# A change to a kernel

A Trainium2 kernel in Tile. Each change is traced through the code before it is run; then its result is given, and at the end why.

## The inputs

The reference program's inputs, by name, type and shape:

~~~text
L0_attn_x: float32 [4, 1024, 256]
L0_attn_W_xproj: float32 [130, 256]
L0_attn_dt_bias: float32 [2]
L0_attn_A_log: float32 [2]
L0_attn_D: float32 [2]
L0_ffn_w1: float32 [256, 1024]
L0_ffn_b1: float32 [1024]
L0_ffn_w2: float32 [1024, 256]
L0_ffn_b2: float32 [256]
L1_attn_Wqkv: float32 [256, 768]
L1_attn_bqkv: float32 [768]
L1_attn_Wout: float32 [256, 256]
L1_attn_bout: float32 [256]
L1_attn_omega: float32 [2, 16, 16, 32]
L1_attn_quad_nodes: float32 [2]
L1_attn_quad_weights: float32 [2]
L1_ffn_router_w: float32 [8, 256]
L1_ffn_expert_bias: float32 [8]
L1_ffn_w1: float32 [8, 512, 256]
L1_ffn_w3: float32 [8, 512, 256]
L1_ffn_w2: float32 [8, 256, 512]
L1_ffn_sw1: float32 [2, 512, 256]
L1_ffn_sw3: float32 [2, 512, 256]
L1_ffn_sw2: float32 [2, 256, 512]
~~~

## The kernel

This version passes the check below.

~~~python
from contextlib import ExitStack
import numpy as np
import concourse.bass as bass
import concourse.tile as tile
from concourse import mybir
from concourse._compat import with_exitstack
from concourse.masks import make_identity, make_lower_triangular, make_upper_triangular
F32 = mybir.dt.float32
AF = mybir.ActivationFunctionType
ALU = mybir.AluOpType
AX = mybir.AxisListType
P = 128
NB, T, D = 4, 1024, 256
TB = 512
NT = TB // P
NBLK = NB * T // TB
KC = D // P
NST, NH1 = 64, 2
HID0 = 1024
NH, HD, NF = 16, 16, 64
NPR = NH // 2
V1 = HD + 1
NE, NSH, HID = 8, 2, 512
LN_EPS = 1e-5
CLIP_LO = float(np.exp(-20.0))
_VEC = {}
_at = 0
for _name, _n in [
    ("dt_bias", NH1), ("A_log", NH1), ("D", NH1), ("b2", D), ("bqkv", 3 * D), ("bout", D), ("rb", NE),
]:
    _VEC[_name] = slice(_at, _at + _n)
    _at += _n
NVEC = _at
NCOL = HID0 // P + 2
ORDER = [0, 2, 1, 3, 4, 6, 5, 7]
@with_exitstack
def two_layers(ctx: ExitStack, tc: tile.TileContext, x, vecs, cols, wx, w1, w2, wqkv, wout, obd, rw, moe, out):
    nc = tc.nc
    const = ctx.enter_context(tc.tile_pool(name="const", bufs=1))
    xp = ctx.enter_context(tc.tile_pool(name="xp", bufs=1))
    xtp = ctx.enter_context(tc.tile_pool(name="xtp", bufs=NBLK + 1))
    sm = ctx.enter_context(tc.tile_pool(name="sm", bufs=2))
    psa = ctx.enter_context(tc.tile_pool(name="psa", bufs=4, space=bass.MemoryType.PSUM))
    psb = ctx.enter_context(tc.tile_pool(name="psb", bufs=2, space=bass.MemoryType.PSUM))
    def bank(name):
        return psa.tile([P, 512], F32, tag="a", name=name)
    def bank2(name):
        return psb.tile([P, 2, 512], F32, tag="b", name=name)
    xv = x.rearrange("b (n c p) d -> (b n) p c d", c=NT, p=P)
    xs = [xp.tile([P, NT, D], F32, tag=f"x{i}", name=f"x{i}") for i in range(NBLK)]
    wx_sb = const.tile([P, KC, 2 + 2 * NST], F32, name="wx_sb")
    vec = const.tile([P, NVEC], F32, name="vec")
    col = const.tile([P, NCOL], F32, name="col")
    wqkv_sb = const.tile([P, KC, 3 * D], F32, name="wqkv_sb")
    wout_sb = const.tile([P, KC, D], F32, name="wout_sb")
    obd_sb = const.tile([P, NPR, P], F32, name="obd_sb")
    rw_sb = const.tile([P, KC, NE], F32, name="rw_sb")
    nc.sync.dma_start(out=xs[0], in_=xv[0])
    nc.sync.dma_start(out=wx_sb, in_=wx)
    nc.sync.dma_start(out=vec, in_=vecs.partition_broadcast(P))
    for i in range(1, NBLK):
        nc.sync.dma_start(out=xs[i], in_=xv[i])
    ident = const.tile([P, P], F32, name="ident")
    make_identity(nc, ident)
    mask_le = const.tile([P, P], F32, name="mask_le")
    make_upper_triangular(nc, mask_le)
    mask_gt = const.tile([P, P], F32, name="mask_gt")
    make_lower_triangular(nc, mask_gt, diag=False)
    ones = const.tile([P, P], F32, name="ones")
    nc.gpsimd.memset(ones, 1.0)
    rev = const.tile([P, NE], F32, name="rev")
    for e in range(NE):
        nc.gpsimd.memset(rev[:, e : e + 1], float(NE - e))
    neg_a = const.tile([P, NH1], F32, name="neg_a")
    nc.scalar.activation(neg_a, vec[:, _VEC["A_log"]], AF.Exp)
    nc.vector.tensor_scalar_mul(neg_a, neg_a, -1.0)
    d_plus = const.tile([P, NH1], F32, name="d_plus")
    nc.vector.tensor_scalar_add(d_plus, vec[:, _VEC["D"]], 1.0)
    def rsqrt(v, shape, tag):
        s = sm.tile(shape, F32, tag=f"{tag}_s", name=f"{tag}_s")
        nc.scalar.activation(s, v, AF.Sqrt)
        r = sm.tile(shape, F32, tag=f"{tag}_r", name=f"{tag}_r")
        nc.vector.reciprocal(r, s)
        nc.vector.tensor_mul(r, r, v)
        nc.vector.tensor_add(s, s, r)
        nc.vector.tensor_scalar_mul(s, s, 0.5)
        nc.vector.reciprocal(r, s)
        return r
    def transposed(i):
        t = xtp.tile([P, KC, TB], F32, tag="xT", name=f"xT{i}")
        for c in range(KC):
            ps = bank(f"ps_t{i}_{c}")
            for j in range(NT):
                nc.tensor.transpose(ps[:, j * P : (j + 1) * P], xs[i][:, j, c * P : (c + 1) * P], ident)
            if c == 0:
                nc.vector.tensor_copy(t[:, c, :], ps)
            else:
                nc.scalar.copy(t[:, c, :], ps)
        return t
    def layernorm(i):
        st = sm.tile([P, NT, 6], F32, tag="ln_st", name=f"ln_st{i}")
        mv = sm.tile([P, NT, 2], F32, tag="ln_mv", name=f"ln_mv{i}")
        v = sm.tile([P, NT], F32, tag="ln_v", name=f"ln_v{i}")
        for j in range(NT):
            nc.vector.bn_stats(st[:, j, :], xs[i][:, j, :])
            nc.vector.bn_aggr(mv[:, j, :], st[:, j, :])
        nc.vector.tensor_scalar_add(v, mv[:, :, 1], LN_EPS)
        r = rsqrt(v, [P, NT], "ln")
        for j in range(NT):
            nc.vector.tensor_scalar(
                xs[i][:, j, :], xs[i][:, j, :], mv[:, j, 0:1], r[:, j : j + 1], ALU.subtract, ALU.mult
            )
    xT = [None] * NBLK
    def ssd_block(i, wk, state):
        xt = transposed(i)
        x_i = xs[i]
        bcT = wk.tile([NST, 2, TB], F32, tag="bcT", name=f"bcT{i}", bufs=2)
        for s in range(2):
            ps = bank(f"ps_bc{i}_{s}")
            for k in range(KC):
                nc.tensor.matmul(
                    ps[:NST, :],
                    wx_sb[:, k, NH1 + s * NST : NH1 + (s + 1) * NST],
                    xt[:, k, :],
                    start=(k == 0),
                    stop=(k == KC - 1),
                )
            nc.scalar.copy(bcT[:, s, :], ps[:NST, :])
        ps = bank(f"ps_dtb{i}").rearrange("p (j n) -> p j n", j=NT)
        for j in range(NT):
            for k in range(KC):
                nc.tensor.matmul(
                    ps[:, j, : NH1 + NST],
                    xt[:, k, j * P : (j + 1) * P],
                    wx_sb[:, k, : NH1 + NST],
                    start=(k == 0),
                    stop=(k == KC - 1),
                )
        dtb = wk.tile([P, NT, NH1 + NST], F32, tag="dtb", name=f"dtb{i}", bufs=2)
        nc.scalar.copy(dtb, ps[:, :, : NH1 + NST])
        def small(tag):
            return sm.tile([P, NT, NH1], F32, tag=f"ssd_{tag}", name=f"ssd_{tag}{i}")
        z, e, w, w2, q, dt, a = (small(t) for t in ("z", "e", "w", "w2", "q", "dt", "a"))
        bias = vec[:, _VEC["dt_bias"]].unsqueeze(1).to_broadcast([P, NT, NH1])
        nc.vector.tensor_add(z, dtb[:, :, :NH1], bias)
        nc.vector.scalar_tensor_tensor(e, z, -1.0, z, ALU.mult, ALU.max)
        nc.scalar.activation(e, e, AF.Exp, scale=-1.0)
        nc.vector.tensor_scalar_add(w, e, 2.0)
        nc.vector.reciprocal(w, w)
        nc.vector.tensor_mul(w, w, e)
        nc.vector.tensor_mul(w2, w, w)
        nc.vector.tensor_scalar_mul(q, w2, 1.0 / 17.0)
        for n in (15.0, 13.0, 11.0, 9.0, 7.0, 5.0, 3.0):
            nc.vector.scalar_tensor_tensor(q, q, 1.0 / n, w2, ALU.add, ALU.mult)
        nc.vector.scalar_tensor_tensor(q, q, 1.0, w, ALU.add, ALU.mult)
        nc.vector.tensor_scalar_max(z, z, 0.0)
        nc.vector.scalar_tensor_tensor(dt, q, 2.0, z, ALU.mult, ALU.add)
        nc.vector.tensor_mul(a, dt, neg_a.unsqueeze(1).to_broadcast([P, NT, NH1]))
        ps = bank(f"ps_cum{i}")
        af = a.rearrange("p j h -> p (j h)")
        n8 = NT * NH1
        for s, m in enumerate((mask_le, mask_gt, ones)):
            nc.tensor.matmul(ps[:, s * n8 : (s + 1) * n8], m, af, start=True, stop=True)
        ex = sm.tile([P, 3, NT, NH1], F32, tag="ssd_ex", name=f"ssd_ex{i}")
        nc.scalar.activation(ex.rearrange("p s j h -> p (s j h)"), ps[:, : 3 * n8], AF.Exp)
        dts = small("dts")
        nc.vector.tensor_mul(dts, dt, ex[:, 1])
        for j in range(NT):
            tok = slice(j * P, (j + 1) * P)
            first, last = i % 2 == 0 and j == 0, i % 2 == 1 and j == NT - 1
            ps = bank(f"ps_seg{i}_{j}")
            nc.tensor.matmul(ps[:, :P], bcT[:, 0, tok], bcT[:, 1, tok], start=True, stop=True)
            am = wk.tile([P, NH1, P], F32, tag="am", name=f"am{i}_{j}", bufs=4)
            for h in range(NH1):
                nc.gpsimd.tensor_scalar_mul(am[:, h, :], mask_gt, a[:, j, h : h + 1])
                nc.tensor.matmul(ps[:, (1 + h) * P : (2 + h) * P], am[:, h, :], mask_le, start=True, stop=True)
            sc = wk.tile([P, P], F32, tag="sc", name=f"sc{i}_{j}", bufs=4)
            nc.vector.tensor_mul(sc, ps[:, :P], mask_le)
            dec = wk.tile([P, NH1, P], F32, tag="dec", name=f"dec{i}_{j}", bufs=4)
            nc.scalar.activation(dec.rearrange("p h l -> p (h l)"), ps[:, P : (1 + NH1) * P], AF.Exp)
            wt = wk.tile([P, NH1, P], F32, tag="wt", name=f"wt{i}_{j}", bufs=4)
            for h in range(NH1):
                nc.vector.scalar_tensor_tensor(
                    wt[:, h, :], sc, dt[:, j, h : h + 1], dec[:, h, :], ALU.mult, ALU.mult
                )
            ps_y = bank2(f"ps_y{i}_{j}").rearrange("p s n -> p (s n)")
            for h in range(NH1):
                nc.tensor.matmul(
                    ps_y[:, h * P : (h + 1) * P], wt[:, h, :], x_i[:, j, h * P : (h + 1) * P], start=True, stop=True
                )
            if not first:
                nc.tensor.matmul(
                    ps_y[:, D : 2 * D], bcT[:, 1, tok], state.rearrange("n h p -> n (h p)"), start=True, stop=True
                )
            if not last:
                ps_s = bank(f"ps_s{i}_{j}")
                bs = wk.tile([P, NH1, NST], F32, tag="bs", name=f"bs{i}_{j}", bufs=4)
                for h in range(NH1):
                    nc.gpsimd.tensor_scalar_mul(bs[:, h, :], dtb[:, j, NH1:], dts[:, j, h : h + 1])
                    nc.tensor.matmul(
                        ps_s[:NST, h * P : (h + 1) * P],
                        bs[:, h, :],
                        x_i[:, j, h * P : (h + 1) * P],
                        start=True,
                        stop=True,
                    )
                new = wk.tile([NST, NH1, P], F32, tag="state", name=f"state{i}_{j}", bufs=4)
                if first:
                    nc.vector.tensor_copy(new.rearrange("n h p -> n (h p)"), ps_s[:NST, :D])
                else:
                    for h in range(NH1):
                        nc.vector.scalar_tensor_tensor(
                            new[:, h, :],
                            state[:, h, :],
                            ex[:NST, 2, j, h : h + 1],
                            ps_s[:NST, h * P : (h + 1) * P],
                            ALU.mult,
                            ALU.add,
                        )
                state = new
            for h in range(NH1):
                xh = x_i[:, j, h * P : (h + 1) * P]
                nc.vector.scalar_tensor_tensor(
                    xh, xh, d_plus[:, h : h + 1], ps_y[:, h * P : (h + 1) * P], ALU.mult, ALU.add
                )
                if not first:
                    nc.vector.scalar_tensor_tensor(
                        xh, ps_y[:, D + h * P : D + (h + 1) * P], ex[:, 0, j, h : h + 1], xh, ALU.mult, ALU.add
                    )
        layernorm(i)
        xT[i] = transposed(i)
        return state
    def ffn_block(i, wk, w1_sb, w2_sb):
        hT = wk.tile([P, HID0 // P, TB], F32, tag="hT", name=f"hT{i}", bufs=2)
        for m in range(HID0 // P):
            ps = bank(f"ps_h{i}_{m}")
            for k in range(KC):
                nc.tensor.matmul(
                    ps, w1_sb[:, k, m * P : (m + 1) * P], xT[i][:, k, :], start=(k == 0), stop=(k == KC - 1)
                )
            nc.scalar.activation(hT[:, m, :], ps, AF.Gelu, bias=col[:, m : m + 1])
        b2 = vec[:, _VEC["b2"]].unsqueeze(1).to_broadcast([P, NT, D])
        nc.gpsimd.tensor_add(xs[i], xs[i], b2)
        for jj in range(NT // 2):
            ps = bank2(f"ps_f{i}_{jj}")
            for s in range(2):
                j = 2 * jj + s
                for m in range(HID0 // P):
                    nc.tensor.matmul(
                        ps[:, s, :D],
                        hT[:, m, j * P : (j + 1) * P],
                        w2_sb[:, m, :],
                        start=(m == 0),
                        stop=(m == HID0 // P - 1),
                    )
            nc.vector.tensor_add(xs[i][:, 2 * jj : 2 * jj + 2, :], ps[:, :, :D], xs[i][:, 2 * jj : 2 * jj + 2, :])
        layernorm(i)
        xT[i] = transposed(i)
    def attn_block(i, wk, kv, fscale, fcap, fbias, csq):
        qk = wk.tile([P, NT, 2 * D], F32, tag="qk", name=f"qk{i}", bufs=2)
        sq = wk.tile([P, NT, 2 * D], F32, tag="qkT", name=f"sq{i}", bufs=1)
        v1 = wk.tile([P, NT, NH * V1], F32, tag="v1", name=f"v1{i}", bufs=2)
        v1h = v1.rearrange("p j (h e) -> p j h e", e=V1)
        nc.gpsimd.memset(v1h[:, :, :, HD : HD + 1], 1.0)
        bq = vec[:, _VEC["bqkv"]]
        for j in range(NT):
            tok = slice(j * P, (j + 1) * P)
            ps = bank2(f"ps_qkv{i}_{j}")
            for s, c0, n in ((0, 0, 2 * D), (1, 2 * D, D)):
                for k in range(KC):
                    nc.tensor.matmul(
                        ps[:, s, :n],
                        xT[i][:, k, tok],
                        wqkv_sb[:, k, c0 : c0 + n],
                        start=(k == 0),
                        stop=(k == KC - 1),
                    )
            nc.vector.tensor_add(qk[:, j, :], ps[:, 0, :], bq[:, : 2 * D])
            nc.vector.tensor_add(
                v1h[:, j, :, :HD],
                ps[:, 1, :D].rearrange("p (h e) -> p h e", e=HD),
                bq[:, 2 * D :].rearrange("p (h e) -> p h e", e=HD),
            )
            nc.gpsimd.tensor_mul(sq[:, j, :], qk[:, j, :], qk[:, j, :])
        ss = sm.tile([P, NT * 2 * NH], F32, tag="ss", name=f"ss{i}")
        nc.vector.tensor_reduce(ss, sq.rearrange("p j (h e) -> p (j h) e", e=HD), AX.X, ALU.add)
        nc.vector.tensor_scalar_max(ss, ss, 1e-24)
        rn = rsqrt(ss, [P, NT * 2 * NH], "qkn")
        qkh = qk.rearrange("p j (h e) -> p (j h) e", e=HD)
        nc.vector.tensor_mul(qkh, qkh, rn.unsqueeze(2).to_broadcast([P, NT * 2 * NH, HD]))
        qkT = wk.tile([P, 4, TB], F32, tag="qkT", name=f"qkT{i}", bufs=1)
        for c in range(4):
            ps = bank(f"ps_qkT{i}_{c}")
            for j in range(NT):
                nc.tensor.transpose(ps[:, j * P : (j + 1) * P], qk[:, j, c * P : (c + 1) * P], ident)
            if c % 2 == 0:
                nc.vector.tensor_copy(qkT[:, c, :], ps)
            else:
                nc.scalar.copy(qkT[:, c, :], ps)
        qf, kf = [], []
        for f in range(NPR):
            for s, fts in ((1, kf), (0, qf)):
                ps = bank(f"ps_p{i}_{f}_{s}")
                nc.tensor.matmul(ps, obd_sb[:, f, :], qkT[:, 2 * s + f // 4, :], start=True, stop=True)
                ft = wk.tile([P, TB], F32, tag="qkf", name=f"{'qk'[s]}f{i}_{f}", bufs=26)
                fts.append(ft)
                nc.vector.tensor_scalar(ft, ps, fscale, fcap, ALU.mult, ALU.min)
                nc.scalar.activation(ft, ft, AF.Exp, bias=fbias)
                if s == 0:
                    nc.vector.tensor_scalar(ft, ft, CLIP_LO, csq, ALU.max, ALU.mult)
                else:
                    nc.vector.tensor_scalar_max(ft, ft, CLIP_LO)
        bout = vec[:, _VEC["bout"]].unsqueeze(1).to_broadcast([P, NT, D])
        nc.gpsimd.tensor_add(xs[i], xs[i], bout)
        for j in range(NT):
            tok = slice(j * P, (j + 1) * P)
            first, last = i % 2 == 0 and j == 0, i % 2 == 1 and j == NT - 1
            sc = []
            for g in range(2):
                ps = bank2(f"ps_sc{i}_{j}_{g}")
                for r in range(4):
                    f = 4 * g + r
                    for s in range(2):
                        rows = slice(s * NF, (s + 1) * NF)
                        nc.tensor.matmul(
                            ps[:, s, r * P : (r + 1) * P], kf[f][rows, tok], qf[f][rows, tok], start=True, stop=True
                        )
                t = wk.tile([P, 8, P], F32, tag="sc", name=f"sc{i}_{j}_{g}", bufs=3)
                nc.vector.tensor_mul(
                    t,
                    ps.rearrange("p s (r t) -> p (s r) t", t=P),
                    mask_le.unsqueeze(1).to_broadcast([P, 8, P]),
                )
                sc.append(t)
            ps_o = bank(f"ps_o{i}_{j}")
            for f in range(NPR):
                c0 = 2 * f * V1
                if not first:
                    nc.tensor.matmul(
                        ps_o[:, c0 : c0 + 2 * V1], qf[f][:, tok], kv[:, f, :], start=True, stop=False
                    )
                for s in range(2):
                    c1 = c0 + s * V1
                    nc.tensor.matmul(
                        ps_o[:, c1 : c1 + V1],
                        sc[f // 4][:, 4 * s + f % 4, :],
                        v1[:, j, c1 : c1 + V1],
                        start=first,
                        stop=first or s == 1,
                    )
            if not last:
                ps_k = bank2(f"ps_k{i}_{j}")
                for f in range(NPR):
                    nc.tensor.transpose(ps_k[:, f // 4, (f % 4) * P : (f % 4 + 1) * P], kf[f][:, tok], ident)
                kt = wk.tile([P, NPR, P], F32, tag="kt", name=f"kt{i}_{j}", bufs=2)
                nc.scalar.copy(kt.rearrange("p f n -> p (f n)"), ps_k.rearrange("p s n -> p (s n)"))
                ps_v = bank(f"ps_v{i}_{j}")[:, : NPR * 2 * V1].rearrange("p (f n) -> p f n", f=NPR)
                for f in range(NPR):
                    nc.tensor.matmul(
                        ps_v[:, f, :], kt[:, f, :], v1[:, j, 2 * f * V1 : 2 * (f + 1) * V1], start=True, stop=True
                    )
                for s in range(2):
                    rows, cs = slice(s * NF, (s + 1) * NF), slice(s * V1, (s + 1) * V1)
                    if first:
                        nc.vector.tensor_copy(kv[rows, :, cs], ps_v[rows, :, cs])
                    else:
                        nc.vector.tensor_add(kv[rows, :, cs], kv[rows, :, cs], ps_v[rows, :, cs])
            oh = ps_o[:, : NH * V1].rearrange("p (h e) -> p h e", e=V1)
            den = sm.tile([P, NH], F32, tag="den", name=f"den{i}_{j}")
            nc.vector.tensor_scalar_max(den.unsqueeze(2), oh[:, :, HD : HD + 1], 1e-6)
            nc.vector.reciprocal(den, den)
            o = wk.tile([P, D], F32, tag="o", name=f"o{i}_{j}", bufs=2)
            nc.vector.tensor_mul(
                o.rearrange("p (h e) -> p h e", e=HD), oh[:, :, :HD], den.unsqueeze(2).to_broadcast([P, NH, HD])
            )
            ps = bank(f"ps_oT{i}_{j}")
            for c in range(KC):
                nc.tensor.transpose(ps[:, c * P : (c + 1) * P], o[:, c * P : (c + 1) * P], ident)
            oT = wk.tile([P, KC, P], F32, tag="oT", name=f"oT{i}_{j}", bufs=2)
            nc.scalar.copy(oT.rearrange("p c t -> p (c t)"), ps[:, :D])
            ps = bank(f"ps_w{i}_{j}")
            for c in range(KC):
                nc.tensor.matmul(ps[:, :D], oT[:, c, :], wout_sb[:, c, :], start=(c == 0), stop=(c == KC - 1))
            nc.vector.tensor_add(xs[i][:, j, :], ps[:, :D], xs[i][:, j, :])
        layernorm(i)
        xT[i] = transposed(i)
    def router(i):
        shape = [P, NT, NE]
        def small(tag, width=NE):
            return sm.tile([P, NT, width], F32, tag=f"rt_{tag}", name=f"rt_{tag}{i}")
        ps = bank(f"ps_r{i}")[:, : NT * NE].rearrange("p (j e) -> p j e", e=NE)
        for j in range(NT):
            for k in range(KC):
                nc.tensor.matmul(
                    ps[:, j, :], xT[i][:, k, j * P : (j + 1) * P], rw_sb[:, k, :], start=(k == 0), stop=(k == KC - 1)
                )
        lg = small("lg")
        nc.vector.tensor_add(lg, ps, vec[:, _VEC["rb"]].unsqueeze(1).to_broadcast(shape))
        revb = rev.unsqueeze(1).to_broadcast(shape)
        tops, hots = [], []
        for n in range(2):
            m, eq, pos = small(f"m{n}", 1), small(f"eq{n}"), small(f"pos{n}", 1)
            nc.vector.tensor_reduce(m, lg, AX.X, ALU.max)
            nc.vector.tensor_tensor(eq, lg, m.to_broadcast(shape), ALU.is_equal)
            nc.vector.tensor_mul(eq, eq, revb)
            nc.vector.tensor_reduce(pos, eq, AX.X, ALU.max)
            nc.vector.tensor_tensor(eq, eq, pos.to_broadcast(shape), ALU.is_equal)
            if n == 0:
                nc.vector.scalar_tensor_tensor(lg, eq, -3.0e38, lg, ALU.mult, ALU.add)
            tops.append(m)
            hots.append(eq)
        e, r = small("e", 1), small("r", 1)
        nc.vector.tensor_sub(e, tops[1], tops[0])
        nc.scalar.activation(e, e, AF.Exp)
        nc.vector.tensor_scalar_add(r, e, 1.0)
        nc.vector.reciprocal(r, r)
        nc.vector.tensor_mul(e, e, r)
        cw = sm.tile(shape, F32, tag=f"cw{i}", name=f"cw{i}", bufs=1)
        nc.vector.tensor_mul(cw, hots[0], r.to_broadcast(shape))
        nc.vector.tensor_mul(hots[1], hots[1], e.to_broadcast(shape))
        nc.vector.tensor_add(cw, cw, hots[1])
        return cw
    def expert_block(i, n, w, wk, cw):
        gT = wk.tile([P, HID // P, TB], F32, tag="gT", name=f"gT{n}_{i}", bufs=3)
        for m in range(HID // P):
            ps = bank2(f"ps_g{n}_{i}_{m}")
            for s in range(2):
                for k in range(KC):
                    nc.tensor.matmul(
                        ps[:, s, :],
                        w[:, 2 * s + k, m * P : (m + 1) * P],
                        xT[i][:, k, :],
                        start=(k == 0),
                        stop=(k == KC - 1),
                    )
            sl = wk.tile([P, TB], F32, tag="sl", name=f"sl{n}_{i}_{m}", bufs=3)
            nc.scalar.activation(sl, ps[:, 0, :], AF.Silu)
            nc.vector.tensor_mul(gT[:, m, :], sl, ps[:, 1, :])
        w2e = w[:, 4:6, :].rearrange("p a (b d) -> p (a b) d", d=D)
        for j in range(NT):
            ps = bank(f"ps_e{n}_{i}_{j}")
            for m in range(HID // P):
                nc.tensor.matmul(
                    ps[:, :D], gT[:, m, j * P : (j + 1) * P], w2e[:, m, :], start=(m == 0), stop=(m == HID // P - 1)
                )
            x_j = xs[i][:, j, :]
            if n < NSH:
                nc.vector.tensor_add(x_j, ps[:, :D], x_j)
            else:
                e = n - NSH
                nc.vector.scalar_tensor_tensor(x_j, ps[:, :D], cw[:, j, e : e + 1], x_j, ALU.mult, ALU.add)
    with tc.tile_pool(name="l0", bufs=1) as wk:
        w1_sb = wk.tile([P, KC, HID0], F32, name="w1_sb")
        w2_sb = wk.tile([P, HID0 // P, D], F32, name="w2_sb")
        nc.sync.dma_start(out=col, in_=cols)
        nc.sync.dma_start(out=w1_sb, in_=w1)
        nc.sync.dma_start(out=w2_sb, in_=w2)
        nc.sync.dma_start(out=wqkv_sb, in_=wqkv)
        nc.sync.dma_start(out=obd_sb, in_=obd)
        nc.sync.dma_start(out=wout_sb, in_=wout)
        nc.sync.dma_start(out=rw_sb, in_=rw)
        states = [None] * NB
        for i in ORDER:
            states[i // 2] = ssd_block(i, wk, states[i // 2])
        for i in ORDER:
            ffn_block(i, wk, w1_sb, w2_sb)
    with tc.tile_pool(name="l1a", bufs=1) as wk:
        node, weight = col[:, NCOL - 2 : NCOL - 1], col[:, NCOL - 1 : NCOL]
        fscale = const.tile([P, 1], F32, name="fscale")
        fcap = const.tile([P, 1], F32, name="fcap")
        fbias = const.tile([P, 1], F32, name="fbias")
        csq = const.tile([P, 1], F32, name="csq")
        v, s, r = (sm.tile([P, 1], F32, tag=f"nd_{t}", name=f"nd_{t}") for t in "vsr")
        nc.vector.tensor_scalar(v, node, 0.0, 2.0, ALU.max, ALU.mult)
        nc.scalar.activation(s, v, AF.Sqrt)
        nc.vector.tensor_scalar_max(r, s, 1e-30)
        nc.vector.reciprocal(r, r)
        nc.vector.tensor_mul(r, r, v)
        nc.vector.tensor_add(s, s, r)
        nc.vector.tensor_scalar_mul(fscale, s, 0.5)
        nc.vector.tensor_scalar_add(fcap, node, 20.0)
        nc.vector.tensor_scalar_mul(fbias, node, -1.0)
        nc.vector.tensor_scalar(csq, weight, 0.0, 1.0 / 32.0, ALU.max, ALU.mult)
        kvs = [None] * NB
        for i in ORDER:
            if i % 2 == 0:
                kvs[i // 2] = wk.tile([P, NPR, 2 * V1], F32, tag="kv", name=f"kv{i}", bufs=4)
                nc.gpsimd.memset(kvs[i // 2], 0.0)
            attn_block(i, wk, kvs[i // 2], fscale, fcap, fbias, csq)
    with tc.tile_pool(name="l1f", bufs=1) as wk:
        cws = [None] * NBLK
        for n in range(NSH + NE):
            w = wk.tile([P, 6, HID], F32, tag="w", name=f"w{n}", bufs=3)
            nc.sync.dma_start(out=w, in_=moe[n])
            for i in range(NBLK):
                if n == 0:
                    cws[i] = router(i)
                expert_block(i, n, w, wk, cws[i])
                if n == NSH + NE - 1:
                    layernorm(i)
                    nc.sync.dma_start(
                        out=out.rearrange("b (n c p) d -> (b n) p c d", c=NT, p=P)[i], in_=xs[i]
                    )
def _rows(w):
    w = np.asarray(w)
    return w.reshape(-1, P, w.shape[-1]).transpose(1, 0, 2)
def _layout(g):
    omega = g["L1_attn_omega"]
    obd = np.zeros((P, NPR, P), omega.dtype)
    for h in range(NH):
        r0, c0 = (h % 8) * HD, (h % 2) * NF
        obd[r0 : r0 + HD, h // 2, c0 : c0 + NF] = omega[:, h].transpose(1, 0, 2).reshape(HD, NF)
    nodes, weights = (np.tile(np.repeat(g[f"L1_attn_quad_{k}"], 32), 2)[:, None] for k in ("nodes", "weights"))
    def expert(w1, w3, w2):
        return np.concatenate([_rows(w1.T), _rows(w3.T), _rows(w2.T).reshape(P, 2, HID)], axis=1)
    f = {k: g[f"L1_ffn_{k}"] for k in ("w1", "w3", "w2", "sw1", "sw3", "sw2")}
    moe = [expert(f["sw1"][i], f["sw3"][i], f["sw2"][i]) for i in range(NSH)]
    moe += [expert(f["w1"][i], f["w3"][i], f["w2"][i]) for i in range(NE)]
    return {
        "x": g["L0_attn_x"],
        "vecs": np.concatenate(
            [
                g["L0_attn_dt_bias"], g["L0_attn_A_log"], g["L0_attn_D"], g["L0_ffn_b2"],
                g["L1_attn_bqkv"], g["L1_attn_bout"], g["L1_ffn_expert_bias"],
            ]
        ),
        "cols": np.concatenate([g["L0_ffn_b1"].reshape(-1, P).T, nodes, weights], axis=1),
        "wx": _rows(g["L0_attn_W_xproj"].T),
        "w1": _rows(g["L0_ffn_w1"]),
        "w2": _rows(g["L0_ffn_w2"]),
        "wqkv": _rows(g["L1_attn_Wqkv"]),
        "wout": _rows(g["L1_attn_Wout"]),
        "obd": obd,
        "rw": _rows(g["L1_ffn_router_w"].T),
        "moe": np.stack(moe),
    }
def kernel(**inputs):
    import concourse.bacc as bacc
    from concourse.bass_utils import run_bass_kernel_spmd
    arrays = {k: np.ascontiguousarray(v) for k, v in _layout({k: np.asarray(v) for k, v in inputs.items()}).items()}
    nc = bacc.Bacc("TRN2", target_bir_lowering=False, num_devices=1)
    args = [
        nc.dram_tensor(f"in_{k}", a.shape, mybir.dt.from_np(a.dtype), kind="ExternalInput").ap()
        for k, a in arrays.items()
    ]
    out = nc.dram_tensor("out", (NB, T, D), F32, kind="ExternalOutput").ap()
    with tile.TileContext(nc) as tc:
        two_layers(tc, *args, out)
    r = run_bass_kernel_spmd(nc, [{f"in_{k}": a for k, a in arrays.items()}], core_ids=[0])
    return r.results[0]["out"]
~~~

## The check

Each version is built for the chip and then run in the instruction-level simulator with its race detector on. The run must end, and the outputs must be finite and agree with the reference within bounds. A version can fail by a data race, a semaphore race, a deadlock, NaN or inf, wrong values, a read of memory that it has not written, or a refusal by the build. The simulator fills memory that was never written with NaN and refuses most reads of bytes that still belong to an earlier tile. Tile gives a tile its slot at its first write; tiles of one tag take their slots in the order in which the code first writes them, while other ready work may be reordered; a deadlock over slots is found when the kernel is built.

## Change 1, to the kernel above

~~~diff
--- before.py
+++ after.py
@@ -32,13 +32,13 @@
     _at += _n
 NVEC = _at
 NCOL = HID0 // P + 2
-ORDER = [0, 2, 1, 3, 4, 6, 5, 7]
+PAIRS = [(0, 2), (1, 3), (4, 6), (5, 7)]
 @with_exitstack
 def two_layers(ctx: ExitStack, tc: tile.TileContext, x, vecs, cols, wx, w1, w2, wqkv, wout, obd, rw, moe, out):
     nc = tc.nc
     const = ctx.enter_context(tc.tile_pool(name="const", bufs=1))
     xp = ctx.enter_context(tc.tile_pool(name="xp", bufs=1))
-    xtp = ctx.enter_context(tc.tile_pool(name="xtp", bufs=NBLK + 1))
+    xtp = ctx.enter_context(tc.tile_pool(name="xtp", bufs=NBLK))
     sm = ctx.enter_context(tc.tile_pool(name="sm", bufs=2))
     psa = ctx.enter_context(tc.tile_pool(name="psa", bufs=4, space=bass.MemoryType.PSUM))
     psb = ctx.enter_context(tc.tile_pool(name="psb", bufs=2, space=bass.MemoryType.PSUM))
@@ -111,8 +111,14 @@
                 xs[i][:, j, :], xs[i][:, j, :], mv[:, j, 0:1], r[:, j : j + 1], ALU.subtract, ALU.mult
             )
     xT = [None] * NBLK
-    def ssd_block(i, wk, state):
+    def in_turns(steps):
+        steps = list(steps)
+        while steps:
+            steps = [g for g in steps if next(g, g) is not g]
+    def ssd_block(i, wk, states):
+        state = states[i // 2]
         xt = transposed(i)
+        yield 1
         x_i = xs[i]
         bcT = wk.tile([NST, 2, TB], F32, tag="bcT", name=f"bcT{i}", bufs=2)
         for s in range(2):
@@ -138,6 +144,7 @@
                 )
         dtb = wk.tile([P, NT, NH1 + NST], F32, tag="dtb", name=f"dtb{i}", bufs=2)
         nc.scalar.copy(dtb, ps[:, :, : NH1 + NST])
+        yield 1
         def small(tag):
             return sm.tile([P, NT, NH1], F32, tag=f"ssd_{tag}", name=f"ssd_{tag}{i}")
         z, e, w, w2, q, dt, a = (small(t) for t in ("z", "e", "w", "w2", "q", "dt", "a"))
@@ -156,6 +163,7 @@
         nc.vector.tensor_scalar_max(z, z, 0.0)
         nc.vector.scalar_tensor_tensor(dt, q, 2.0, z, ALU.mult, ALU.add)
         nc.vector.tensor_mul(a, dt, neg_a.unsqueeze(1).to_broadcast([P, NT, NH1]))
+        yield 1
         ps = bank(f"ps_cum{i}")
         af = a.rearrange("p j h -> p (j h)")
         n8 = NT * NH1
@@ -165,6 +173,7 @@
         nc.scalar.activation(ex.rearrange("p s j h -> p (s j h)"), ps[:, : 3 * n8], AF.Exp)
         dts = small("dts")
         nc.vector.tensor_mul(dts, dt, ex[:, 1])
+        yield 1
         for j in range(NT):
             tok = slice(j * P, (j + 1) * P)
             first, last = i % 2 == 0 and j == 0, i % 2 == 1 and j == NT - 1
@@ -183,6 +192,7 @@
                 nc.vector.scalar_tensor_tensor(
                     wt[:, h, :], sc, dt[:, j, h : h + 1], dec[:, h, :], ALU.mult, ALU.mult
                 )
+            yield 1
             ps_y = bank2(f"ps_y{i}_{j}").rearrange("p s n -> p (s n)")
             for h in range(NH1):
                 nc.tensor.matmul(
@@ -217,7 +227,7 @@
                             ALU.mult,
                             ALU.add,
                         )
-                state = new
+                states[i // 2] = state = new
             for h in range(NH1):
                 xh = x_i[:, j, h * P : (h + 1) * P]
                 nc.vector.scalar_tensor_tensor(
@@ -227,9 +237,10 @@
                     nc.vector.scalar_tensor_tensor(
                         xh, ps_y[:, D + h * P : D + (h + 1) * P], ex[:, 0, j, h : h + 1], xh, ALU.mult, ALU.add
                     )
+            yield 1
         layernorm(i)
+        yield 1
         xT[i] = transposed(i)
-        return state
     def ffn_block(i, wk, w1_sb, w2_sb):
         hT = wk.tile([P, HID0 // P, TB], F32, tag="hT", name=f"hT{i}", bufs=2)
         for m in range(HID0 // P):
@@ -239,6 +250,7 @@
                     ps, w1_sb[:, k, m * P : (m + 1) * P], xT[i][:, k, :], start=(k == 0), stop=(k == KC - 1)
                 )
             nc.scalar.activation(hT[:, m, :], ps, AF.Gelu, bias=col[:, m : m + 1])
+        yield 1
         b2 = vec[:, _VEC["b2"]].unsqueeze(1).to_broadcast([P, NT, D])
         nc.gpsimd.tensor_add(xs[i], xs[i], b2)
         for jj in range(NT // 2):
@@ -254,7 +266,9 @@
                         stop=(m == HID0 // P - 1),
                     )
             nc.vector.tensor_add(xs[i][:, 2 * jj : 2 * jj + 2, :], ps[:, :, :D], xs[i][:, 2 * jj : 2 * jj + 2, :])
+        yield 1
         layernorm(i)
+        yield 1
         xT[i] = transposed(i)
     def attn_block(i, wk, kv, fscale, fcap, fbias, csq):
         qk = wk.tile([P, NT, 2 * D], F32, tag="qk", name=f"qk{i}", bufs=2)
@@ -282,12 +296,14 @@
                 bq[:, 2 * D :].rearrange("p (h e) -> p h e", e=HD),
             )
             nc.gpsimd.tensor_mul(sq[:, j, :], qk[:, j, :], qk[:, j, :])
+        yield 1
         ss = sm.tile([P, NT * 2 * NH], F32, tag="ss", name=f"ss{i}")
         nc.vector.tensor_reduce(ss, sq.rearrange("p j (h e) -> p (j h) e", e=HD), AX.X, ALU.add)
         nc.vector.tensor_scalar_max(ss, ss, 1e-24)
         rn = rsqrt(ss, [P, NT * 2 * NH], "qkn")
         qkh = qk.rearrange("p j (h e) -> p (j h) e", e=HD)
         nc.vector.tensor_mul(qkh, qkh, rn.unsqueeze(2).to_broadcast([P, NT * 2 * NH, HD]))
+        yield 1
         qkT = wk.tile([P, 4, TB], F32, tag="qkT", name=f"qkT{i}", bufs=1)
         for c in range(4):
             ps = bank(f"ps_qkT{i}_{c}")
@@ -297,12 +313,13 @@
                 nc.vector.tensor_copy(qkT[:, c, :], ps)
             else:
                 nc.scalar.copy(qkT[:, c, :], ps)
+        yield 1
         qf, kf = [], []
         for f in range(NPR):
             for s, fts in ((1, kf), (0, qf)):
                 ps = bank(f"ps_p{i}_{f}_{s}")
                 nc.tensor.matmul(ps, obd_sb[:, f, :], qkT[:, 2 * s + f // 4, :], start=True, stop=True)
-                ft = wk.tile([P, TB], F32, tag="qkf", name=f"{'qk'[s]}f{i}_{f}", bufs=26)
+                ft = wk.tile([P, TB], F32, tag="qkf", name=f"{'qk'[s]}f{i}_{f}", bufs=4 * NPR)
                 fts.append(ft)
                 nc.vector.tensor_scalar(ft, ps, fscale, fcap, ALU.mult, ALU.min)
                 nc.scalar.activation(ft, ft, AF.Exp, bias=fbias)
@@ -310,6 +327,7 @@
                     nc.vector.tensor_scalar(ft, ft, CLIP_LO, csq, ALU.max, ALU.mult)
                 else:
                     nc.vector.tensor_scalar_max(ft, ft, CLIP_LO)
+        yield 1
         bout = vec[:, _VEC["bout"]].unsqueeze(1).to_broadcast([P, NT, D])
         nc.gpsimd.tensor_add(xs[i], xs[i], bout)
         for j in range(NT):
@@ -325,13 +343,14 @@
                         nc.tensor.matmul(
                             ps[:, s, r * P : (r + 1) * P], kf[f][rows, tok], qf[f][rows, tok], start=True, stop=True
                         )
-                t = wk.tile([P, 8, P], F32, tag="sc", name=f"sc{i}_{j}_{g}", bufs=3)
+                t = wk.tile([P, 8, P], F32, tag="sc", name=f"sc{i}_{j}_{g}", bufs=2)
                 nc.vector.tensor_mul(
                     t,
                     ps.rearrange("p s (r t) -> p (s r) t", t=P),
                     mask_le.unsqueeze(1).to_broadcast([P, 8, P]),
                 )
                 sc.append(t)
+            yield 1
             ps_o = bank(f"ps_o{i}_{j}")
             for f in range(NPR):
                 c0 = 2 * f * V1
@@ -352,7 +371,7 @@
                 ps_k = bank2(f"ps_k{i}_{j}")
                 for f in range(NPR):
                     nc.tensor.transpose(ps_k[:, f // 4, (f % 4) * P : (f % 4 + 1) * P], kf[f][:, tok], ident)
-                kt = wk.tile([P, NPR, P], F32, tag="kt", name=f"kt{i}_{j}", bufs=2)
+                kt = wk.tile([P, NPR, P], F32, tag="kt", name=f"kt{i}_{j}", bufs=1)
                 nc.scalar.copy(kt.rearrange("p f n -> p (f n)"), ps_k.rearrange("p s n -> p (s n)"))
                 ps_v = bank(f"ps_v{i}_{j}")[:, : NPR * 2 * V1].rearrange("p (f n) -> p f n", f=NPR)
                 for f in range(NPR):
@@ -365,6 +384,7 @@
                         nc.vector.tensor_copy(kv[rows, :, cs], ps_v[rows, :, cs])
                     else:
                         nc.vector.tensor_add(kv[rows, :, cs], kv[rows, :, cs], ps_v[rows, :, cs])
+            yield 1
             oh = ps_o[:, : NH * V1].rearrange("p (h e) -> p h e", e=V1)
             den = sm.tile([P, NH], F32, tag="den", name=f"den{i}_{j}")
             nc.vector.tensor_scalar_max(den.unsqueeze(2), oh[:, :, HD : HD + 1], 1e-6)
@@ -382,7 +402,9 @@
             for c in range(KC):
                 nc.tensor.matmul(ps[:, :D], oT[:, c, :], wout_sb[:, c, :], start=(c == 0), stop=(c == KC - 1))
             nc.vector.tensor_add(xs[i][:, j, :], ps[:, :D], xs[i][:, j, :])
+            yield 1
         layernorm(i)
+        yield 1
         xT[i] = transposed(i)
     def router(i):
         shape = [P, NT, NE]
@@ -460,10 +482,10 @@
         nc.sync.dma_start(out=wout_sb, in_=wout)
         nc.sync.dma_start(out=rw_sb, in_=rw)
         states = [None] * NB
-        for i in ORDER:
-            states[i // 2] = ssd_block(i, wk, states[i // 2])
-        for i in ORDER:
-            ffn_block(i, wk, w1_sb, w2_sb)
+        for pair in PAIRS:
+            in_turns(ssd_block(i, wk, states) for i in pair)
+        for pair in PAIRS:
+            in_turns(ffn_block(i, wk, w1_sb, w2_sb) for i in pair)
     with tc.tile_pool(name="l1a", bufs=1) as wk:
         node, weight = col[:, NCOL - 2 : NCOL - 1], col[:, NCOL - 1 : NCOL]
         fscale = const.tile([P, 1], F32, name="fscale")
@@ -482,11 +504,12 @@
         nc.vector.tensor_scalar_mul(fbias, node, -1.0)
         nc.vector.tensor_scalar(csq, weight, 0.0, 1.0 / 32.0, ALU.max, ALU.mult)
         kvs = [None] * NB
-        for i in ORDER:
-            if i % 2 == 0:
-                kvs[i // 2] = wk.tile([P, NPR, 2 * V1], F32, tag="kv", name=f"kv{i}", bufs=4)
-                nc.gpsimd.memset(kvs[i // 2], 0.0)
-            attn_block(i, wk, kvs[i // 2], fscale, fcap, fbias, csq)
+        for pair in PAIRS:
+            for i in pair:
+                if i % 2 == 0:
+                    kvs[i // 2] = wk.tile([P, NPR, 2 * V1], F32, tag="kv", name=f"kv{i}", bufs=2)
+                    nc.gpsimd.memset(kvs[i // 2], 0.0)
+            in_turns(attn_block(i, wk, kvs[i // 2], fscale, fcap, fbias, csq) for i in pair)
     with tc.tile_pool(name="l1f", bufs=1) as wk:
         cws = [None] * NBLK
         for n in range(NSH + NE):
~~~

### Trace

1. The hunks in order.
   - `ORDER` becomes `PAIRS = [(0, 2), (1, 3), (4, 6), (5, 7)]`.
   - `xtp` goes from 9 to 8 slots.
   - `in_turns` is new: it runs a list of generators round robin.
   - `ssd_block` becomes a generator over `states`, with yields between its stages. It uses, among others, tags `xT`, `bcT`, `dtb`, `ssd_*`, `state` and the PSUM tags `a` and `b`.
   - `ffn_block` gets three yields (tags `hT`, `xT`).
   - `attn_block` gets yields after the qkv loop, after the normalisation, after the `qkT` copies, after the features, twice per `j`, and after `layernorm`. `qkf` goes from 26 to 32 slots, `sc` from 3 to 2, `kt` from 2 to 1.
   - The drivers call `in_turns` per pair; `kv` goes from 4 to 2 slots.

2. Does `in_turns` run and end? `steps = [g for g in steps if next(g, g) is not g]` advances each generator one stage. A stage yields 1, which is kept; an exhausted generator returns `g` itself and is dropped. Stage k of the first block is therefore written, then stage k of the second, then stage k+1 of the first. All stages run.

3. Does the state reach its successor? `state = states[i // 2]` runs at the first `next`, and pair (1, 3) starts only after (0, 2) is exhausted. Blocks 0 and 1 map to entry 0, blocks 2 and 3 to entry 1, so the two members of a pair never share an entry. `states[i // 2] = state = new` is set before the yield. For block 1 the first `j` reads block 0's last state. Tag `state` has 4 slots; two chains need an old and a new one each, which is 4. This closes.

4. `xtp` with 8 slots: in pair (5, 7) six finished `xT` are live and `xt5`, `xt7` make eight. `xT5` then needs a release; the last reads of `xt5` are the `ps_dtb` matmuls in stage 2, long before. In the ffn all eight are live, and new `xT0` follows the stage 1 reads of old `xT0`. It closes.

5. SSD tags with two blocks alive: `ssd_*`, `bcT` and `dtb` each have 2 slots, one per block. `am`, `sc`, `dec` and `wt` have 4, and each block holds at most one per tag across a yield. Tag `a` banks are all evacuated inside the stage that fills them: `ps_t`, `ps_bc`, `ps_dtb`, `ps_cum`, `ps_seg`, `ps_s`. `ps_y` is filled and read in one stage. `hT` has 2 slots for two blocks. No cycle here.

6. Attention stage 1, pair (0, 2). Tag `qkT` has `bufs=1` and is shared by `sq` and `qkT`. The order of first writes is now sq0, sq2, qkT0, qkT2. sq2's first write, `nc.gpsimd.tensor_mul(sq[:, j, :], ...)`, waits for sq0's reader, `nc.vector.tensor_reduce(ss, ...)`, which is written after it. Is that a cycle? The reduce needs only sq0 and an `ss` slot; block 2's earlier VectorE adds do not touch sq2. The reduce is ready work that can be scheduled ahead, sq0 is released, and sq2 proceeds. No cycle. qkT0 then follows sq2's reduce, which is in stage 2, before it in the code.

7. Attention stage 3, pair (0, 2). Block 0 fills four tag `a` banks, ps_qkT0_0 to ps_qkT0_3, and copies them into qkT0, which now holds the single `qkT` slot. Then comes `yield 1`, so block 2's stage 3 is written before block 0's stage 4. Block 2 does `ps = bank(f"ps_qkT{i}_{c}")` for c = 0..3 and transposes `qk` into each. `psa` has `bufs=4`, so these four take all four slots, as soon as block 0's copies release them.

8. Who releases ps_qkT2_0 to ps_qkT2_3? Only the copies `nc.vector.tensor_copy(qkT[:, c, :], ps)` and `nc.scalar.copy(qkT[:, c, :], ps)` into qkT2. The first of these is qkT2's first write and needs the one `qkT` slot, which qkT0 holds. No copy of the four can run without it.

9. Who releases qkT0? Its readers are the matmuls in block 0's stage 4: `nc.tensor.matmul(ps, obd_sb[:, f, :], qkT[:, 2 * s + f // 4, :], ...)`, sixteen of them, f = 0..7 with s = 1, 0. Each writes `bank(f"ps_p{i}_{f}_{s}")`, a tag `a` tile. In code order ps_p0_0_1 comes after ps_qkT2_3, so its first write comes after those of the four ps_qkT2 tiles, and it is the fifth.

10. Can reordering break the loop? As step 6 showed, ready work may move ahead, but first writes within one tag keep code order. ps_p0_0_1 cannot take a tag `a` slot ahead of ps_qkT2_0 to ps_qkT2_3, and those four occupy all four slots. The waits are: ps_p0_0_1 waits for a ps_qkT2 bank; that bank waits for a copy into qkT2; the copy waits for the `qkT` slot; the slot waits for the ps_p0 matmuls. The cycle is closed and does not depend on timing. In the version before, block 0's features were all written before block 2 used tag `a`, so the loop was not there.

11. The remaining places. `qkf` at 32 holds two blocks' 16 each. `sc` at 2: block 2's score tiles wait for block 0's `ps_o` matmuls, which need only a tag `a` bank; with ps_o0 and ps_o2 kept over a yield two banks remain for ps_v, ps_oT and ps_w. ps_k0 uses tag `b` after the ps_sc2 tiles, which are evacuated once sc0 is released. `kt` at 1 is written and read in one stage. `kv` at 2: kv4 waits for block 1's last read, written earlier. None of these adds a cycle.

12. Space in `l1a` and `xtp`, per partition: `qkf` +6 × 2048 = +12288; `sc` −4096; `kt` −4096; `kv` −2 × 8 × 34 × 4 = −2176; `xT` −4096. The net is −2176 bytes, so no new refusal for space.

13. Weighing: state order, `xT`, the feature tiles and space all close. The `qkT` tag with one slot, against four `psa` banks held by block 2's transposes, gives a slot cycle that occurs on every schedule in the first attention pair. As it is a deadlock over slots, it should be found when the kernel is built, before any value is computed. The forecast is a deadlock.

Verdict before the run: it deadlocks (chance of passing: 4 in 100).

### Result

The version deadlocked.

~~~text
DeadlockException: Deadlock detected!
Tile v11_3856 (needed by I-3857, InstMemset from kernel.py::278) is waiting for a slot of tag 'v1' of pool 'l1a' (bufs=2); all of that tag's slots are held by v10_2794, v12_2830.
Tile kv4_4888 (needed by I-4889, InstMemset from kernel.py::511) is waiting for a slot of tag 'kv' of pool 'l1a' (bufs=2); all of that tag's slots are held by kv0_2788, kv2_2790.
Tile qkT2_2913 (needed by I-2919, InstTensorCopy from kernel.py::313) is waiting for a slot of tag 'qkT' of pool 'l1a' (bufs=1); all of that tag's slots are held by qkT0_2888.
Tile ps_p0_0_1_2938 (needed by I-2939, InstMatmult from kernel.py::321) is waiting for a slot of tag 'a' of pool 'psa' (bufs=4); all of that tag's slots are held by ps_qkT2_0_2914, ps_qkT2_1_2920, ps_qkT2_2_2926, ps_qkT2_3_2932.
If the tiles on a line above must be live at the same time, raise bufs= for their tag or give some of them another tag.
  line 570, in kernel: with tile.TileContext(nc) as tc:
~~~

## Trying a fix

Steps 7 to 10: `qkT2_2913` waits for the slot of `qkT0_2888`, and `ps_p0_0_1_2938` waits behind ps_qkT2_0 to ps_qkT2_3. Block 0's projections must be written before block 2's transposes; a second 8192-byte `qkT` slot would strain SBUF, so one yield goes.

~~~diff
--- before.py
+++ after.py
@@ -314,5 +314,4 @@
             else:
                 nc.scalar.copy(qkT[:, c, :], ps)
-        yield 1
         qf, kf = [], []
         for f in range(NPR):
~~~

All sixteen ps_p0 tiles now precede ps_qkT2_0 in tag `a`, and they need only qkT0 and `qkf` slots, of which 32 serve two blocks of 16. So qkT0 is released before block 2 needs its slot. Space is unchanged. The remaining risk is a loop in the score stages, hidden until now, where `sc` has two slots, `kt` one, and two `ps_o` banks stay held; each wait there appears to point backwards in code order. Chance of passing: 88 in 100.

The patched version passed the check.

The run confirms that writing block 0's projections before block 2's transposes ends the deadlock; the patched version was not run on a chip. It cures the fault for the check and gives up one turn of the interleaving.

- "must be written before" is too strong: `bank2` for the projections is another place, untested.
- "need only qkT0 and `qkf` slots" omits tag `a` banks.
- Not each wait "points backwards": sc2_0_0 waits for the later-written ps_o0 matmuls.

## Why change 1 failed

The deciding rule is the check's stated one: tiles of one tag are first written in the order in which the code writes them. Other ready work may move ahead, but no first write goes ahead of a waiting first write of its own tag.

In the passing kernel, `for i in ORDER` wrote all of block 0's attention before block 2's, so one `qkT` slot was enough.

On a chip. The build stops while the instructions are being ordered, so no program exists and nothing reaches a chip.

The trace in hindsight. The forecast of the deadlock was right; steps 7 to 10 decided it. Step 1 is false where it says that `attn_block` yields twice per `j`: the diff adds three yields there, after the scores, after the `kv` update and after the add into `xs[i][:, j, :]`. The deadlock does not rest on that count, since the cycle lies before the `j` loop.

The result settles step 6's doubt: qkT0 held the slot, so the `sq0`/`sq2` order did not block. Step 11's closings for `sc`, `kt` and `kv` lay behind the deadlock. The patched version ran through them with those three counts unchanged, and passed. The lines for v11 and kv4 in the message were likely consequences, as both tiles waited for tiles of blocks 0 and 2, and the patch changed neither count.

To carry over. When blocks are interleaved stage by stage, check for each tag whose slots are all held across a yield whether the second block can fill every slot of another tag with tiles that it releases only once it has a slot of the first tag. Then check whether the first block must draw from that other tag to release the slots it holds.
